# Expert phase of the AdaLN + attention + MoE kernel: second PSUM output accumulator and earlier split of the w1 weights

A Trainium2 kernel in raw Bass, reviewed for correctness before it was run.

## The reference

~~~python
import numpy as np
import jax
import jax.numpy as jnp
def _softmax(x, axis=-1):
    return jax.nn.softmax(x, axis=axis)
def _gelu(x):
    return jax.nn.gelu(x, approximate=True)
def _silu(x):
    return jax.nn.silu(x)
def _sigmoid(x):
    return jax.nn.sigmoid(x)
def _layernorm(x, axis=-1, eps=1e-05):
    m = jnp.mean(x, axis=axis, keepdims=True)
    v = jnp.var(x, axis=axis, keepdims=True)
    return (x - m) / jnp.sqrt(v + eps)
def _scatter_add(tgt, idx, src, axis=0):
    return tgt.at[idx].add(src)
def _segment_sum(src, seg, n):
    return jax.ops.segment_sum(src, seg, n)
kernel_name = 'mk_adaln_d1_jaxref_r8_f899e5'
def setup_inputs(seed: int=0):
    np.random.seed(seed)
    _w = jnp.asarray
    def _L0_attn_setup():
        import jax, jax.numpy as jnp
        import numpy as np
        FP32_EPS = 1.1920929e-07
        def rms_norm(x):
            return x * jax.lax.rsqrt(jnp.mean(x * x, axis=-1, keepdims=True) + FP32_EPS)
        key = jax.random.key(seed)
        k1, k2, k3, k4 = jax.random.split(key, 4)
        n_embd, n_qkv = (128, 128)
        B, T = (4, 1024)
        def casted_init(k, out_f, in_f):
            s = 3.0 ** 0.5 * in_f ** (-0.5)
            return jax.random.uniform(k, (out_f, in_f), jnp.float32, -s, s)
        return {'x': jax.random.normal(k1, (B, T, n_embd), jnp.float32), 'w_qkv': casted_init(k2, 3 * n_qkv, n_embd), 'w_swiglu': casted_init(k3, 2 * n_embd, n_qkv), 'w_out': casted_init(k4, n_embd, n_embd)}
    _L0_attn_in = _L0_attn_setup()
    def _L0_ffn_setup():
        import jax, jax.numpy as jnp
        import numpy as np
        import math
        D_MODEL = 128
        N_EXPERTS = 16
        D_FF = 512
        CAP_FACTOR = 1.25
        MIN_CAPACITY = 4
        def _capacity(num_tokens, num_experts):
            cap = math.floor(CAP_FACTOR * num_tokens / num_experts)
            cap += cap % 2
            return max(cap, MIN_CAPACITY)
        def _top1_router(gate_logits, capacity):
            s, e = gate_logits.shape
            probs = jax.nn.softmax(gate_logits, axis=-1)
            top1 = jnp.argmax(gate_logits, axis=-1)
            mask = jax.nn.one_hot(top1, e, dtype=jnp.int32)
            ranks = jnp.cumsum(mask, axis=0) - 1
            mask = mask * (ranks < capacity).astype(jnp.int32)
            rank1 = jnp.sum(mask * ranks, axis=-1)
            ranks_oh = jax.nn.one_hot(rank1, capacity, dtype=probs.dtype)
            weight = mask.astype(probs.dtype) * probs
            combine_weights = weight[:, :, None] * ranks_oh[:, None, :]
            sec_mask = combine_weights > 0
            return (combine_weights, sec_mask)
        key = jax.random.key(seed)
        k1, k2, k3, k4 = jax.random.split(key, 4)
        x = jax.random.normal(k1, (4, 256, D_MODEL), dtype=jnp.float32)
        gate_w = jax.random.normal(k2, (N_EXPERTS, D_MODEL), dtype=jnp.float32) * math.sqrt(0.1 / D_MODEL)
        w1 = jax.random.normal(k3, (N_EXPERTS, D_MODEL, D_FF), dtype=jnp.float32) * (1.0 / math.sqrt(D_MODEL))
        w2 = jax.random.normal(k4, (N_EXPERTS, D_FF, D_MODEL), dtype=jnp.float32) * (1.0 / math.sqrt(D_FF))
        return {'x': x, 'gate_w': gate_w, 'w1': w1, 'w2': w2}
    _L0_ffn_in = _L0_ffn_setup()
    _L0_c = _w((lambda *s: np.random.randn(*s).astype(np.float32) * 0.05)(8, 128))
    _L0_wmod = _w((lambda *s: np.random.randn(*s).astype(np.float32) * 0.05)(128, 6 * 128) * 128 ** (-0.5))
    _d = {'L0_attn_x': _L0_attn_in['x'], 'L0_attn_w_qkv': _L0_attn_in['w_qkv'], 'L0_attn_w_swiglu': _L0_attn_in['w_swiglu'], 'L0_attn_w_out': _L0_attn_in['w_out'], 'L0_ffn_gate_w': _L0_ffn_in['gate_w'], 'L0_ffn_w1': _L0_ffn_in['w1'], 'L0_ffn_w2': _L0_ffn_in['w2'], 'L0_c': _L0_c, 'L0_wmod': _L0_wmod}
    _x0 = _d['L0_attn_x']
    _d['L0_attn_x'] = jax.random.normal(jax.random.fold_in(jax.random.key(seed), 1), (8, 512, 128), dtype=_x0.dtype)
    del _x0
    return _d
def reference(L0_attn_x, L0_attn_w_qkv, L0_attn_w_swiglu, L0_attn_w_out, L0_ffn_gate_w, L0_ffn_w1, L0_ffn_w2, L0_c, L0_wmod):
    def _L0_attn_ref(x, w_qkv, w_swiglu, w_out):
        import jax, jax.numpy as jnp
        import numpy as np
        FP32_EPS = 1.1920929e-07
        def rms_norm(x):
            return x * jax.lax.rsqrt(jnp.mean(x * x, axis=-1, keepdims=True) + FP32_EPS)
        qkv = jnp.einsum('btd,ed->bte', rms_norm(x), w_qkv)
        q, k, v = jnp.split(qkv, 3, axis=-1)
        q = rms_norm(q)
        k = rms_norm(k)
        w = jnp.exp(k)
        kv = w * v
        w = jnp.cumsum(w, axis=1)
        kv = jnp.cumsum(kv, axis=1)
        y = kv / (w + 1e-06)
        y = jax.nn.sigmoid(q) * y
        uv = jnp.einsum('bte,fe->btf', y, w_swiglu)
        u, g = jnp.split(uv, 2, axis=-1)
        return x + jnp.einsum('btd,ed->bte', u * jax.nn.silu(g), w_out)
    def _L0_ffn_ref(x, gate_w, w1, w2):
        import jax, jax.numpy as jnp
        import numpy as np
        import math
        D_MODEL = 128
        N_EXPERTS = 16
        D_FF = 512
        CAP_FACTOR = 1.25
        MIN_CAPACITY = 4
        def _capacity(num_tokens, num_experts):
            cap = math.floor(CAP_FACTOR * num_tokens / num_experts)
            cap += cap % 2
            return max(cap, MIN_CAPACITY)
        def _top1_router(gate_logits, capacity):
            s, e = gate_logits.shape
            probs = jax.nn.softmax(gate_logits, axis=-1)
            top1 = jnp.argmax(gate_logits, axis=-1)
            mask = jax.nn.one_hot(top1, e, dtype=jnp.int32)
            ranks = jnp.cumsum(mask, axis=0) - 1
            mask = mask * (ranks < capacity).astype(jnp.int32)
            rank1 = jnp.sum(mask * ranks, axis=-1)
            ranks_oh = jax.nn.one_hot(rank1, capacity, dtype=probs.dtype)
            weight = mask.astype(probs.dtype) * probs
            combine_weights = weight[:, :, None] * ranks_oh[:, None, :]
            sec_mask = combine_weights > 0
            return (combine_weights, sec_mask)
        tokens = x.reshape(-1, D_MODEL)
        s = tokens.shape[0]
        capacity = _capacity(s, N_EXPERTS)
        gate_logits = tokens.astype(jnp.float32) @ gate_w.T
        combine_weights, sec_mask = _top1_router(gate_logits, capacity)
        dispatch = jnp.einsum('sec,sd->ecd', sec_mask.astype(tokens.dtype), tokens)
        h = jax.nn.gelu(jnp.einsum('ecd,edf->ecf', dispatch, w1))
        expert_out = jnp.einsum('ecf,efd->ecd', h, w2)
        out = jnp.einsum('sec,ecd->sd', combine_weights.astype(tokens.dtype), expert_out)
        return out.reshape(x.shape)
    x = L0_attn_x
    mod = (_silu(L0_c) @ L0_wmod).reshape(L0_c.shape[0], 6, 1, -1)
    sa, ca, ga, sb, cb, gb = (mod[:, 0], mod[:, 1], mod[:, 2], mod[:, 3], mod[:, 4], mod[:, 5])
    ga = (2 * (ga >= 0) - 1) * jnp.maximum(jnp.abs(ga), 0.25)
    gb = (2 * (gb >= 0) - 1) * jnp.maximum(jnp.abs(gb), 0.25)
    h = _layernorm(x, axis=-1) * (1 + ca) + sa
    x = x + ga * _L0_attn_ref(h, L0_attn_w_qkv, L0_attn_w_swiglu, L0_attn_w_out)
    h = _layernorm(x, axis=-1) * (1 + cb) + sb
    x = x + gb * _L0_ffn_ref(h, L0_ffn_gate_w, L0_ffn_w1, L0_ffn_w2)
    return x
_drawn_inputs = setup_inputs
def setup_inputs(seed=0):
    import zlib
    import numpy as np
    out = dict(_drawn_inputs(seed))
    spreads = {}
    factors = {'L0_attn_w_qkv': 8.0,
     'L0_attn_w_swiglu': 7.444,
     'L0_attn_w_out': 7.459,
     'L0_ffn_gate_w': 25.848,
     'L0_ffn_w1': 27.04,
     'L0_ffn_w2': 24.32}
    for name, (base, spread) in spreads.items():
        noise = np.random.default_rng([zlib.crc32(name.encode()), seed]).standard_normal(out[name].shape)
        drawn = base * np.exp(spread * noise) if base else spread * noise
        out[name] = jnp.asarray(drawn.astype(out[name].dtype))
    for name, factor in factors.items():
        out[name] = (out[name] * factor).astype(out[name].dtype)
    return out
~~~

## The kernel before

This version passed the check below.

Parts that the change does not touch are left out, as marked.

~~~python
import concourse.bass as bass
from concourse import mybir
from contextlib import ExitStack
def adaln_attention_moe(
    nc: bass.Bass,
    x_d: bass.AP,
    w_qkv_d: bass.AP,
    w_swiglu_d: bass.AP,
    w_out_d: bass.AP,
    gate_w_d: bass.AP,
    w1_d: bass.AP,
    w2_d: bass.AP,
    c_d: bass.AP,
    wmod_d: bass.AP,
    out_d: bass.AP,
):
    f32 = mybir.dt.float32
    f32r = mybir.dt.float32r
    bf16 = mybir.dt.bfloat16
    i32 = mybir.dt.int32
    ALU = mybir.AluOpType
    ACT = mybir.ActivationFunctionType
    X = mybir.AxisListType.X
    P = 128
    NB, T, D = x_d.shape
    NJ = T // P
    NTOK = NB * T
    NE, _, FF = w1_d.shape
    NF = FF // P
    CAP = int(1.25 * NTOK / NE)
    CAP += CAP % 2
    NSLOT = NE * CAP
    NPAIR = NE // 2
    PS = 2 * CAP
    NS = PS // P
    EPS_RMS = 1.1920929e-07
    EPS_LN = 1e-05
    NOWHERE = 1 << 20
    C_X1, C_GP, C_TOK, ROW = D, 2 * D, 3 * D, 3 * D + 2
    SA, CA, GA, SB, CB, GB = range(6)
    disp_d = nc.dram_tensor("dispatched_rows", [NSLOT, ROW], f32, kind="Internal").ap()
    ctx = ExitStack()
    with ctx:
        def sb(name, shape, dt=f32):
            return ctx.enter_context(nc.sbuf_tensor(name, shape, dt))
        def sem(name):
            return ctx.enter_context(nc.semaphore(name))
        bank01 = ctx.enter_context(nc.psum_tensor("bank01", [P, 1024], f32))
        bank67 = ctx.enter_context(nc.psum_tensor("bank67", [P, 1024], f32))
        bank2, bank3, bank4, bank5 = [
            ctx.enter_context(nc.psum_tensor(f"bank{n}", [P, 512], f32)) for n in (2, 3, 4, 5)]
        ps_qk = bank01[:, :].rearrange("p (j c) -> p j c", j=NJ)
        ps_t = bank2[:, :]
        ps_rank = bank2[:, 0:NJ * NE]
        ps_v = bank3[:, :].rearrange("p (j c) -> p j c", j=NJ)
        ps_mh = bank3[:, 0:NJ]
        ps_w = bank4[:, :]
        ps_logit = bank4[:, 0:NJ * NE]
        ps_kv = bank5[:, :]
        ps_u = bank67[:, 0:512]
        ps_g = bank67[:, 512:1024]
        ps_xt = bank01[:, 0:PS]
        ps_y = bank67[:, 0:PS]
        ps_h = [bank2, bank3, bank4]
        ps_o = bank5[:, 0:CAP]
        ident = sb("ident", [P, P])
        tri = sb("tri", [P, T])
        tri_b = sb("tri_b", [P, P], bf16)
        ones_b = sb("ones_b", [P, P], bf16)
        eps = sb("eps", [P, 4])
        rev_i = sb("rev_i", [P, NJ * NE], i32)
        rev = sb("rev", [P, NJ, NE])
        tokid = sb("tokid", [P, NTOK // P], i32)
        blank = sb("blank", [P, ROW])
        c_sb = sb("c_sb", [NB, D])
        c_e = sb("c_e", [NB, D])
        c_s = sb("c_s", [NB, D])
        c_T = sb("c_T", [P, NB])
        wmod = sb("wmod", [P, 6, D])
        mod = sb("mod", [P, 6, NB])
        mod_r = sb("mod_r", [P, 6, NB])
        sgn = sb("sgn", [P, 2, NB])
        wqkv = sb("wqkv", [P, 3, D])
        wqkvT = sb("wqkvT", [P, 3 * D])
        wsw = sb("wsw", [P, 2, D])
        wswT = sb("wswT", [P, 2 * D])
        wout = sb("wout", [P, D])
        gw = sb("gw", [NE, D])
        gwT = sb("gwT", [P, NE])
        diag_ga = sb("diag_ga", [P, NB, D])
        diag_gb = sb("diag_gb", [P, NB, D])
        woga = sb("woga", [P, NB, D])
        gb_row = sb("gb_row", [P, NB, D])
        x_all = sb("x_all", [P, NB, NJ, D])
        st1 = sb("st1", [P, NJ, 6])
        mv1 = sb("mv1", [P, NJ, 2])
        ln1 = sb("ln1", [P, NJ])
        rs1 = sb("rs1", [P, NJ])
        xh = sb("xh", [P, NJ, D])
        NHT = 5
        hT = [sb(f"hT{n}", [P, T]) for n in range(NHT)]
        hsq = sb("hsq", [P, T])
        ssq = sb("ssq", [P, NJ, 2])
        junk = sb("junk", [P, 2 * NJ, D])
        mh = sb("mh", [P, NJ])
        nrm = sb("nrm", [P, 3 * NJ])
        nrl = sb("nrl", [P, 3 * NJ])
        nrr = sb("nrr", [P, 3 * NJ])
        qkn = sb("qkn", [P, 2 * NJ, D])
        hin, rest, HT, xth, xtl = [], [], [], [], []
        with ExitStack() as routed:
            def expert_buffers(buffers, name, shape, dt=f32):
                for n in range(2):
                    buffers.append(routed.enter_context(nc.sbuf_tensor(f"{name}{n}", shape, dt)))
            expert_buffers(hin, "hin", [P, NS, D])
            expert_buffers(rest, "rest", [P, NS, ROW - D])
            expert_buffers(HT, "HT", [P, NF, CAP])
            expert_buffers(xth, "xth", [P, PS], f32r)
            expert_buffers(xtl, "xtl", [P, PS], f32r)
        ewkv = [sb(f"ewkv{n}", [P, NJ + 1, 3, D]) for n in range(2)]
        lq = sb("lq", [P, T])
# ... lines 122 to 130 left out
        GT = [sb(f"GT{n}", [P, T]) for n in range(2)]
# ... lines 132 to 153 left out
        w1 = [sb(f"w1_{n}", [P, 2, FF]) for n in range(2)]
        w2 = [sb(f"w2_{n}", [P, 2, NF, D]) for n in range(2)]
        w1h, w1l = [[sb(f"{name}{n}", [P, 2, NF, P], f32r) for n in range(2)]
                    for name in ("w1h", "w1l")]
        OT = qkn[:, 0:NS, :].rearrange("p n d -> p (n d)")
# ... lines 159 to 189 left out
        pool_past = sem("pool_past")
        w1h_done, w1l_done, xth_done = sem("w1h_done"), sem("w1l_done"), sem("xth_done")
        x1_out, scattered = sem("x1_out"), sem("scattered")
        w1_in = [sem(f"w1_in{n}") for n in range(2)]
        w2_in = [sem(f"w2_in{n}") for n in range(2)]
        hin_in = [sem(f"hin_in{n}") for n in range(2)]
        rest_in = [sem(f"rest_in{n}") for n in range(2)]
        final_out = [sem(f"final_out{n}") for n in range(2)]
        xt_ps, xt_done, h_ps, h_done, o_ps, o_done, y_ps, yw_done, fin_done = [
            sem(n) for n in ("xt_ps", "xt_done", "h_ps", "h_done", "o_ps", "o_done", "y_ps",
                             "yw_done", "fin_done")]
        def after(eng, s, b, lag=0):
            if isinstance(b, int) and b - lag < 0:
                return
            eng.wait_ge(s, b + 1 - lag)
        def carry_waits(eng, s):
            eng.sem_inc(s, 1)
        def batches(steps, early=(), first=None, second=None):
            for i in range(NB + max(lag for lag, _ in steps)):
                for lag, step in steps:
                    if 0 <= i - lag < NB and not (i == lag and step in early):
                        step(i - lag)
                if i == 0 and first:
                    first()
                if i == 1 and second:
                    second()
        freed = {"v": (mod_step, 2), "w": (mod1_done, 1)}
# ... lines 217 to 220 left out
        HEAD = CAP // P
        LAST_PARTS = ((NPAIR - 1, 0, HEAD), (NPAIR, HEAD, NS))
        def in_pairs(eng, chain):
            for i in range(2):
                chain(i, i % 2, i // 2)
            with eng.Fori(1, NPAIR // 2 - 1) as p:
                for u in range(2):
                    chain(2 * p + u, u, p)
            for i in range(NPAIR - 2, NPAIR):
                chain(i, i % 2, i // 2)
        block = ctx.enter_context(nc.Block())
        @block.sync
        def _(sp):
            sp.dma_start(c_sb[:, :], c_d).then_inc(c_in, 16)
            x_v = x_d.rearrange("b (j p) d -> p b j d", p=P)
            sp.dma_start(x_all[:, 0, :, :], x_v[:, 0, :, :]).then_inc(x_in[0], 16)
            sp.dma_start(wmod[:, :, :], wmod_d.rearrange("i (m d) -> i m d", m=6)
                         ).then_inc(wmod_in, 16)
            sp.dma_start(wqkv[:, :, :], w_qkv_d.rearrange("(m e) d -> e m d", m=3)).then_inc(w_in, 16)
            sp.dma_start(wsw[:, :, :], w_swiglu_d.rearrange("(m e) d -> e m d", m=2)).then_inc(w_in, 16)
            sp.dma_start(wout[:, :], w_out_d).then_inc(w_in, 16)
            sp.dma_start(gw[:, :], gate_w_d).then_inc(w_in, 16)
            for b in range(1, NB):
                sp.dma_start(x_all[:, b, :, :], x_v[:, b, :, :]).then_inc(x_in[b], 16)
            sp.wait_ge(pool_setup, 8)
            disp_v = disp_d.rearrange("(n p) c -> p n c", p=P)
            for q in range(NPAIR):
                sp.dma_start(disp_v[:, q * NS:(q + 1) * NS, :],
                             blank[:, :].unsqueeze(1).to_broadcast([P, NS, ROW])).then_inc(blank_out, 16)
            def load_w1(i, par):
                sp.dma_start(w1[par][:, :, :], w1_d[bass.ds(2 * i, 2), :, :].rearrange("e d f -> d e f")
                             ).then_inc(w1_in[par], 16)
            def load_w2(i, par):
                sp.dma_start(w2[par][:, :, :, :].rearrange("p e f d -> p e (f d)"),
                             w2_d[bass.ds(2 * i, 2), :, :].rearrange("e (p f) d -> p e (f d)", f=NF)
                             ).then_inc(w2_in[par], 16)
            for i in range(2):
                load_w1(i, i)
                load_w2(i, i)
            for b in range(NB):
                sp.wait_ge(x1_done, b + 1)
                sp.dma_start(out_d[b, :, :].rearrange("(j p) d -> p j d", p=P),
                             rows[:, b, :, C_X1:C_X1 + D]).then_inc(x1_out, 16)
            sp.wait_ge(scattered, 16 * NB * NJ)
            def slots_of(i):
                return disp_d[bass.ds(i * PS, PS), :].rearrange("(n p) c -> p n c", p=P)
            def load_h2(i, par):
                sp.dma_start(hin[par][:, :, :], slots_of(i)[:, :, 0:D]).then_inc(hin_in[par], 16)
            def load_pair(i, par, k):
                if not isinstance(i, int) or 1 <= i < NPAIR - 1:
                    sp.wait_ge(xt_ps, i)
                if not (isinstance(i, int) and i == NPAIR - 1):
                    load_h2(i + 1, 1 - par)
                if not isinstance(i, int) or 1 <= i < NPAIR - 1:
                    sp.wait_ge(w1l_done, i)
                    load_w1(i + 1, 1 - par)
                if not isinstance(i, int) or i >= 2:
                    sp.wait_ge(o_ps, 2 * i - 2)
                    load_w2(i, par)
                    sp.wait_ge(final_out[par], 16 * NS * k)
                sp.dma_start(rest[par][:, :, :], slots_of(i)[:, :, D:ROW]).then_inc(rest_in[par], 16)
            load_h2(0, 0)
            in_pairs(sp, load_pair)
            sp.wait_ge(x1_out, 16 * NB)
            for par in range(2):
                sp.wait_ge(final_out[par], 16 * NS * NPAIR // 2)
        @block.gpsimd
        def _(pool):
            pool.memset(ident[:, :], 0.0).then_inc(pool_setup, 1)
            pool.memset(tri[:, :], 1.0).then_inc(pool_setup, 1)
            pool.memset(blank[:, :], 0.0).then_inc(pool_setup, 1)
            pool.memset(ones_b[:, :], 1.0).then_inc(pool_setup, 1)
            pool.memset(seen[:, :], 0.0).then_inc(pool_setup, 1)
            pool.iota(rev_i[:, :], pattern=[[0, NJ], [-1, NE]], base=NE, channel_multiplier=0
                      ).then_inc(pool_setup, 1)
            pool.iota(tokid[:, :], pattern=[[P, NTOK // P]], base=0, channel_multiplier=1
                      ).then_inc(pool_setup, 1)
            pool.wait_ge(pool_setup, 7)
            pool.memset(blank[:, C_TOK:C_TOK + 1].bitcast(i32), NOWHERE).then_inc(pool_setup, 1)
            pool.affine_select(out=ident[:, :], in_=ident[:, :], compare_op=ALU.not_equal, fill=1.0,
                               base=0, pattern=[[-1, P]], channel_multiplier=1).then_inc(consts, 1)
            pool.affine_select(out=tri[:, 0:P], in_=tri[:, 0:P], compare_op=ALU.is_ge, fill=0.0,
                               base=0, pattern=[[1, P]], channel_multiplier=-1).then_inc(consts, 1)
            pool.wait_ge(consts, 2)
            pool.tensor_copy(tri_b[:, :], tri[:, 0:P]).then_inc(consts, 1)
            rows_t = rows[:, :, :, :].rearrange("p b j c -> p (b j) c")
            pool.tensor_copy(rows_t[:, :, C_TOK].bitcast(i32), tokid[:, :])
            pool.memset(rows_t[:, :, C_TOK + 1], 0.0)
            pool.tensor_copy(rev[:, :, :].rearrange("p j e -> p (j e)"), rev_i[:, :]).then_inc(consts, 1)
            def squares(b):
                after(pool, hT_done, b)
                after(pool, mh_ps, b, 1)
                pool.tensor_tensor(hsq[:, :], hT[b % NHT][:, :], hT[b % NHT][:, :], ALU.mult
                                   ).then_inc(hsq_done, 1)
            def pair_sums(b):
                after(pool, kv_done, b)
                t = ewkv[b % 2]
                pool.tensor_tensor(t[:, NJ, 1:3, :], t[:, 0, 1:3, :], t[:, 1, 1:3, :], ALU.add
                                   ).then_inc(pair_done, 1)
            def log_denominator(b):
# ... lines 321 to 337 left out
            def scatter(b):
                if b == 0:
                    pool.wait_ge(blank_out, 16 * NPAIR)
                pool.wait_ge(gp_done, b + 1)
                after(pool, h2_done, b)
                after(pool, slot_done, b)
                for j in range(NJ):
                    pool.indirect_dma_start(
                        out=disp_d, out_offset=bass.IndirectOffsetOnAxis(ap=slot[:, b, j:j + 1], axis=0),
                        in_=rows[:, b, j, :], in_offset=None, bounds_check=NSLOT - 1,
                        oob_is_err=False).then_inc(scattered, 16)
            batches([
                (3, silu), (2, log_denominator), (0, squares), (5, gate_rows),
                (1, pair_sums), (5, scatter)])
            pool.wait_ge(x1_out, 16 * NB)
            last_token = pool.to_reg(NTOK - 1)
            def send(i, par, k):
                if isinstance(i, int) and i == NPAIR - 1:
                    for part, n0, n1 in LAST_PARTS:
                        send_tiles(part, par, n0, n1)
# ... lines 358 to 371 left out
        def _(act):
# ... lines 373 to 443 left out
                    act.wait_ge(mod_done, 1)
                after(act, xh2T_ps, b)
                after(act, h2_ps, b, 1)
                act.activation(h2T[:, :], ps_t, ACT.Identity, bias=mod[:, SB, b:b + 1],
                               scale=mod[:, CB, b:b + 1]).then_inc(h2T_done, 1)
            def h2_rows(b):
                after(act, h2_ps, b)
                act.copy(rows[:, b, :, 0:D], ps_g.rearrange("p (j d) -> p j d", d=D)).then_inc(h2_done, 1)
            def exp_logits(b):
                after(act, dl_done, b)
                after(act, psm_done, b, 1)
                act.activation(pe_[:, :, :], dl[:, :, :], ACT.Exp).then_inc(pe_done, 1)
            act.wait_ge(c_in, 16)
            act.activation(c_e[:, :], c_sb[:, :], ACT.Exp, scale=-1.0).then_inc(c_step, 1)
            ln1_scale(0)
            act.wait_ge(wt_ps, 1)
            act.mul(wqkvT[:, 0:D], bank01[:, 0:D], -1.0)
            act.copy(wqkvT[:, D:3 * D], bank01[:, D:3 * D])
            act.copy(wswT[:, :], bank01[:, 512:512 + 2 * D])
            act.copy(gwT[:, :], bank01[:, 512 + 2 * D:512 + 2 * D + NE]).then_inc(wt_done, 1)
            def copy_rows():
                for n, (dst, src) in enumerate(((woga, ps_w), (woga, ps_kv), (gb_row, ps_u), (gb_row, ps_t))):
                    act.wait_ge(row_ps, n + 1)
                    half = n % 2
                    act.copy(dst[:, 4 * half:4 * half + 4, :], src.rearrange("p (b d) -> p b d", d=D)
                             ).then_inc(row_done, 1)
            batches([
                (5, normalize2), (3, reciprocal), (0, ln1_scale), (2, log_q),
                (1, square_sums), (5, modulate2), (3, exp_g), (1, rms_scales), (3, log_g),
                (2, log_w), (3, sigmoid_g), (0, modulate1), (4, ln2_scale), (5, h2_rows),
                (5, exp_logits), (1, exp_qk)], early=(ln1_scale,), second=copy_rows)
            HB = 3
            def w1_high(i, par, k):
                act.wait_ge(w1_in[par], 16 * (k + 1))
                if not isinstance(i, int) or i >= 2:
                    act.wait_ge(h_ps, 2 * NF * (i - 1))
                act.copy(w1h[par][:, :, :, :], w1[par][:, :, :].rearrange("p e (m f) -> p e f m", f=NF)
                         ).then_inc(w1h_done, 1)
            def xt_high(i, par):
                after(act, xt_ps, i)
                if not isinstance(i, int) or i >= 2:
                    act.wait_ge(h_ps, 2 * NF * (i - 1))
                act.copy(xth[par][:, :], ps_xt).then_inc(xth_done, 1)
            act.preload_act_table_set("gelu_apprx_tanh_and_others")
            act.wait_ge(scattered, 16 * NB * NJ)
            act.wait_ge(x1_out, 16 * NB)
            w1_high(0, 0, 0)
            xt_high(0, 0)
            def experts(i, par, k):
                last = isinstance(i, int) and i == NPAIR - 1
                for c in range(2 * NF):
                    e, f = c // NF, c % NF
                    if c == 2 * NF - 1 and not last:
                        w1_high(i + 1, 1 - par, k + par)
                        xt_high(i + 1, 1 - par)
                    act.wait_ge(h_ps, 2 * NF * i + c + 1)
                    if f == 0 and (not isinstance(i, int) or i >= 1):
                        act.wait_ge(o_ps, 2 * i - 1 + e)
                    act.activation(HT[e][:, f, :], ps_h[c % HB][:, 0:CAP], ACT.Gelu_apprx_tanh
                                   ).then_inc(h_done, 1)
            in_pairs(act, experts)
        @block.vector
        def _(dve):
            def stats1(b):
                dve.wait_ge(x_in[b], 16)
                for j in range(NJ):
                    last = dve.bn_stats(st1[:, j, :], x_all[:, b, j, :])
                last.then_inc(ln1_st, 1)
            def aggregate1(b):
                dve.wait_ge(ln1_st, b + 1)
                after(dve, ln1_ln, b, 1)
                for j in range(NJ):
                    last = dve.bn_aggr(mv1[:, j, :], st1[:, j, :])
                last.then_inc(ln1_mv, 1)
            def normalize1(b):
                after(dve, ln1_rs, b)
                after(dve, xhT_ps, b, 1)
                for j in range(NJ):
                    last = dve.tensor_scalar(xh[:, j, :], x_all[:, b, j, :], mv1[:, j, 0:1],
                                             rs1[:, j:j + 1], ALU.subtract, ALU.mult)
                last.then_inc(xh_done, 1)
            def h_means(b):
                after(dve, mh_ps, b)
                after(dve, nrl_done, b, 1)
                dve.tensor_scalar(nrm[:, 2 * NJ:3 * NJ], ps_mh, 1.0 / D, EPS_RMS, ALU.mult, ALU.add)
                dve.tensor_scalar(mh[:, :], ps_mh, EPS_RMS / D, EPS_RMS * EPS_RMS, ALU.mult, ALU.add
                                  ).then_inc(nrm_a, 1)
            def qk_means(b):
                after(dve, ssq_done, b)
                dve.wait_ge(nrm_a, b + 1)
                dve.scalar_tensor_tensor(nrm[:, 0:2 * NJ].rearrange("p (j m) -> p j m", m=2), ssq[:, :, :],
                                         1.0 / D, mh[:, :].unsqueeze(2).to_broadcast([P, NJ, 2]),
                                         ALU.mult, ALU.add).then_inc(nrm_b, 1)
            def normalize_qk(b):
                after(dve, nrr_done, b)
                after(dve, qk_ps, b)
                after(dve, ssq_done, b)
                after(dve, ew_done, b, 1)
                dve.tensor_tensor(qkn[:, :, :], ps_qk.rearrange("p j (m d) -> p (j m) d", m=2),
                                  nrr[:, 0:2 * NJ].unsqueeze(2).to_broadcast([P, 2 * NJ, D]), ALU.mult
                                  ).then_inc(qkn_done, 1)
            def weigh_v(b):
                after(dve, v_ps, b)
                after(dve, ew_done, b)
                t = ewkv[b % 2]
# ... lines 549 to 610 left out
            def slots(b):
# ... lines 612 to 622 left out
                dve.wait_ge(rank_done, b + 1)
                dve.scalar_tensor_tensor(sl_a[:, :], best[:, b, :], -float(CAP), rank[:, :], ALU.mult, ALU.add)
                dve.tensor_scalar(sl_o[:, :], rank[:, :], float(CAP), float(NOWHERE), ALU.is_gt, ALU.mult
                                  ).then_inc(sl_done, 1)
                dve.wait_ge(sl_done, b + 1)
                dve.scalar_tensor_tensor(slot[:, b, :], sl_a[:, :], float(NE * CAP - 1), sl_o[:, :],
                                         ALU.add, ALU.add).then_inc(slot_done, 1)
            dve.memset(eps[:, 0:1], EPS_LN)
# ... lines 631 to 658 left out
                last = dve.tensor_tensor(mod[:, m, :], mod[:, m, :], mod_r[:, m, :], ALU.max)
            last.then_inc(mod_step, 1)
            dve.wait_ge(mod_step, 4)
            for m in (GA, GB):
                last = dve.tensor_scalar(mod[:, m, :], mod[:, m, :], 0.25, None, ALU.max)
            last.then_inc(mod_step, 1)
            dve.wait_ge(mod_step, 5)
            for n, m in enumerate((GA, GB)):
                last = dve.scalar_tensor_tensor(mod[:, m, :], sgn[:, n, :], -1.0, mod[:, m, :],
                                                ALU.add, ALU.mult)
            last.then_inc(mod_done, 1)
            def diagonals():
                dve.wait_ge(mod_done, 1)
                for dst, m in ((diag_ga, GA), (diag_gb, GB)):
                    dve.tensor_tensor(dst[:, :, :], ident[:, :].unsqueeze(1).to_broadcast([P, NB, D]),
                                      mod[:, m, :].unsqueeze(2).to_broadcast([P, NB, D]), ALU.mult
                                      ).then_inc(diag_done, 1)
            dve.wait_ge(consts, 4)
            batches([
                (0, stats1), (0, aggregate1), (2, weigh_v), (3, divide), (0, normalize1),
                (1, h_means), (3, clamp_g), (4, residual), (1, qk_means), (4, stats2),
                (1, normalize_qk), (4, aggregate2), (5, top1), (4, shift2), (3, gate_u),
                (5, top_prob), (5, slots)], early=(stats1, aggregate1, normalize1), second=diagonals)
            def w1_low(i, par):
                after(dve, w1h_done, i)
                dve.tensor_tensor(w1l[par][:, :, :, :],
                                  w1[par][:, :, :].rearrange("p e (m f) -> p e f m", f=NF),
                                  w1h[par][:, :, :, :].bitcast(f32), ALU.subtract).then_inc(w1l_done, 1)
            def xt_low(i, par):
                after(dve, xth_done, i)
                dve.tensor_tensor(xtl[par][:, :], ps_xt, xth[par][:, :].bitcast(f32), ALU.subtract
                                  ).then_inc(xt_done, 1)
            def combine(i, par, k, n0=0, n1=NS):
                after(dve, y_ps, i)
                dve.wait_ge(rest_in[par], 16 * (k + 1))
                after(dve, fin_done, i, 1)
                dve.tensor_tensor(yw[:, n0:n1, :], ps_y.rearrange("p (n d) -> p n d", d=D)[:, n0:n1, :],
                                  rest[par][:, n0:n1, C_GP - D:C_GP], ALU.mult).then_inc(yw_done, 1)
                dve.wait_ge(yw_done, i + 1)
                if not isinstance(i, int) or i >= 2:
                    dve.wait_ge(final_out[par], 16 * NS * k)
                dve.tensor_tensor(fin[par][:, n0:n1, :], yw[:, n0:n1, :],
                                  rest[par][:, n0:n1, C_X1 - D:C_X1], ALU.add).then_inc(fin_done, 1)
            def experts(i, par, k):
                if not isinstance(i, int) or i >= 1:
                    combine(i - 1, 1 - par, k - 1 + par)
                if not (isinstance(i, int) and i == NPAIR - 1):
                    w1_low(i + 1, 1 - par)
                for e in range(2):
                    dve.wait_ge(o_ps, 2 * i + e + 1)
                    if e == 0:
                        after(dve, y_ps, i, 1)
                    dve.tensor_copy(OT[:, e * CAP:(e + 1) * CAP], ps_o).then_inc(o_done, 1)
                    if e == 0 and not (isinstance(i, int) and i == NPAIR - 1):
                        xt_low(i + 1, 1 - par)
                    if isinstance(i, int) and i == NPAIR - 1:
                        part, n0, n1 = LAST_PARTS[e]
                        combine(part, par, k, n0, n1)
            w1_low(0, 0)
            xt_low(0, 0)
            in_pairs(dve, experts)
        @block.tensor
        def _(pe):
            def transpose1(b):
                after(pe, xh_done, b)
                claim(pe, "t", hT_done, b)
                for j in range(NJ):
                    last = pe.transpose(ps_t[:, j * P:(j + 1) * P], xh[:, j, :], ident[:, :])
                last.then_inc(xhT_ps, 1)
            def h_square_sums(b):
                after(pe, hsq_done, b)
                claim(pe, "v", nrm_a, b)
                for j in range(NJ):
                    last = pe.matmul(ps_mh[:, j:j + 1], hsq[:, j * P:(j + 1) * P], tri[:, P:P + 1],
                                     start=True, stop=True)
                last.then_inc(mh_ps, 1)
            def project_qk(b):
                after(pe, hT_done, b)
                claim(pe, "qk", qkn_done, b)
                for j in range(NJ):
                    last = pe.matmul(ps_qk[:, j, :], hT[b % NHT][:, j * P:(j + 1) * P], wqkvT[:, 0:2 * D],
                                     start=True, stop=True)
                last.then_inc(qk_ps, 1)
            def project_v(b):
                after(pe, hT_done, b)
                claim(pe, "v", kv_done, b)
                for j in range(NJ):
                    last = pe.matmul(ps_v[:, j, :], hT[b % NHT][:, j * P:(j + 1) * P],
                                     wqkvT[:, 2 * D:3 * D], start=True, stop=True)
                last.then_inc(v_ps, 1)
            def transpose_q(b):
                after(pe, ew_done, b)
                claim(pe, "g", lq_done, b)
                for j in range(NJ):
                    last = pe.transpose(ps_g[:, j * P:(j + 1) * P], ewkv[b % 2][:, j, 0, :], ident[:, :])
                last.then_inc(eqT_ps, 1)
            def running_sum(ps, t, m):
                pe.matmul(ps[:, 0:2 * P], t[:, 0, m, :], tri[:, 0:2 * P], start=True, stop=False)
                pe.matmul(ps[:, P:2 * P], t[:, 1, m, :], tri[:, 0:P], start=False, stop=False)
                pe.matmul(ps[:, 2 * P:4 * P], t[:, NJ, m, :], tri[:, P:3 * P], start=False, stop=False)
                pe.matmul(ps[:, 2 * P:4 * P], t[:, 2, m, :], tri[:, 0:2 * P], start=False, stop=False)
                return pe.matmul(ps[:, 3 * P:4 * P], t[:, 3, m, :], tri[:, 0:P], start=False, stop=True)
            def sum_w(b):
                after(pe, pair_done, b)
# ... lines 763 to 841 left out
                pe.wait_ge(diag_done, 2)
                ones = tri[:, P:2 * P]
                for n, (bank, dst, lhsT, diag) in enumerate((
                        ("w", ps_w, wout[:, :], diag_ga), ("kv", ps_kv, wout[:, :], diag_ga),
                        ("u", ps_u, ones, diag_gb), ("t", ps_t, ones, diag_gb))):
                    claim(pe, bank, row_done, n)
                    half = n % 2
                    pe.matmul(dst, lhsT, diag[:, 4 * half:4 * half + 4, :].rearrange("p b d -> p (b d)"),
                              start=True, stop=True).then_inc(row_ps, 1)
            batches([
                (5, transpose2), (1, h_square_sums), (3, project_g), (2, sum_w),
                (0, transpose1), (2, sum_kv), (5, logits), (5, h2_back), (3, project_u),
                (1, project_v), (5, ranks), (0, project_qk), (1, transpose_q),
                (3, project_out)], early=(transpose1,), second=row_products)
            HB = 3
            def xt(i, par, k):
                pe.wait_ge(hin_in[par], 16 * (k + 1))
                after(pe, xt_done, i, 1)
                for n in range(NS):
                    last = pe.transpose(ps_xt[:, n * P:(n + 1) * P], hin[par][:, n, :], ident[:, :])
                last.then_inc(xt_ps, 1)
            def rows_back(i, outputs=None, n0=0, n1=NS):
                pe.wait_ge(o_done, 2 * i + 2 if outputs is None else outputs)
                after(pe, yw_done, i, 1)
                for n in range(n0, n1):
                    last = pe.transpose(ps_y[:, n * P:(n + 1) * P], OT[:, n * P:(n + 1) * P], ident[:, :])
                last.then_inc(y_ps, 1)
            def experts(i, par, k):
                first = isinstance(i, int) and i == 0
                after(pe, xt_done, i)
                after(pe, w1l_done, i)
                pe.wait_ge(w2_in[par], 16 * (k + 1))
                def inner(c):
                    e, f = c // NF, c % NF
                    if c >= HB:
                        pe.wait_ge(h_done, 2 * NF * i + c - HB + 1)
                    elif not first:
                        back = max(q for q in range(2 * NF) if q % HB == c)
                        pe.wait_ge(h_done, 2 * NF * i + (back - 2 * NF + 1))
                    for n, (w, x) in enumerate(((w1h, xth), (w1h, xtl), (w1l, xth))):
                        last = pe.matmul(ps_h[c % HB][:, 0:CAP], w[par][:, e, f, :],
                                         x[par][:, e * CAP:(e + 1) * CAP], start=(n == 0), stop=(n == 2))
                    last.then_inc(h_ps, 1)
                def outer(e):
                    if e == 1 or not first:
                        pe.wait_ge(o_done, 2 * i + e)
                    for f in range(NF):
                        pe.wait_ge(h_done, 2 * NF * i + e * NF + f + 1)
                        last = pe.matmul(ps_o, w2[par][:, e, f, :], HT[e][:, f, :],
                                         start=(f == 0), stop=(f == NF - 1))
                    last.then_inc(o_ps, 1)
                for c in range(NF):
                    inner(c)
                if not first:
                    rows_back(i - 1)
                for c in range(NF, 2 * NF - 1):
                    inner(c)
                outer(0)
                last = isinstance(i, int) and i == NPAIR - 1
                if not last:
                    xt(i + 1, 1 - par, k + par)
                inner(2 * NF - 1)
                if last:
                    part, n0, n1 = LAST_PARTS[0]
                    rows_back(part, 2 * NPAIR - 1, n0, n1)
                outer(1)
                if last:
                    part, n0, n1 = LAST_PARTS[1]
                    rows_back(part, 2 * NPAIR, n0, n1)
            xt(0, 0, 0)
            in_pairs(pe, experts)
_INS = ['L0_attn_x', 'L0_attn_w_qkv', 'L0_attn_w_swiglu', 'L0_attn_w_out', 'L0_ffn_gate_w', 'L0_ffn_w1',
        'L0_ffn_w2', 'L0_c', 'L0_wmod']
_OUTS = [((8, 512, 128), 'float32')]
def kernel(**inputs):
    import numpy as _np
    import concourse.bacc as _bacc
    from concourse import mybir as _mybir
    from concourse.bass_utils import run_bass_kernel_spmd as _run
    nc = _bacc.Bacc("TRN2", target_bir_lowering=False, num_devices=1)
    arrays, args = {}, []
    for name in _INS:
        a = _np.ascontiguousarray(inputs[name])
        arrays[f"in_{name}_dram"] = a
        args.append(nc.dram_tensor(f"in_{name}_dram", a.shape, _mybir.dt.from_np(a.dtype), kind="ExternalInput").ap())
    for i, (shape, dtype) in enumerate(_OUTS):
        dt = _mybir.dt.from_np(_np.dtype(dtype))
        args.append(nc.dram_tensor(f"out_{i}_dram", shape, dt, kind="ExternalOutput").ap())
    adaln_attention_moe(nc, *args)
    r = _run(nc, [arrays], core_ids=[0])
    got = tuple(r.results[0][f"out_{i}_dram"] for i in range(len(_OUTS)))
    return got[0]
~~~

## The change

The change takes serial waits out of the expert-pair pipeline. Each expert of a pair gets its own PSUM accumulator for the second product, the new one in the unused columns of `bank67` beside `ps_y`, so the second product need not wait for the first to be evacuated. The high/low split of `w1` and its load move about one pair earlier. The ScalarEngine no longer waits for the row scatters and the x1 stores before it starts on the first weights.

~~~diff
--- before.py
+++ after.py
@@ -61,9 +61,9 @@
         ps_g = bank67[:, 512:1024]
         ps_xt = bank01[:, 0:PS]
         ps_y = bank67[:, 0:PS]
         ps_h = [bank2, bank3, bank4]
-        ps_o = bank5[:, 0:CAP]
+        ps_o = [bank5[:, 0:CAP], bank67[:, PS:PS + CAP]]
         ident = sb("ident", [P, P])
         tri = sb("tri", [P, T])
         tri_b = sb("tri_b", [P, P], bf16)
         ones_b = sb("ones_b", [P, P], bf16)
@@ -270,11 +270,11 @@
                 if not isinstance(i, int) or 1 <= i < NPAIR - 1:
                     sp.wait_ge(xt_ps, i)
                 if not (isinstance(i, int) and i == NPAIR - 1):
                     load_h2(i + 1, 1 - par)
-                if not isinstance(i, int) or 1 <= i < NPAIR - 1:
-                    sp.wait_ge(w1l_done, i)
-                    load_w1(i + 1, 1 - par)
+                if not isinstance(i, int) or i < NPAIR - 2:
+                    sp.wait_ge(w1l_done, i + 1)
+                    load_w1(i + 2, par)
                 if not isinstance(i, int) or i >= 2:
                     sp.wait_ge(o_ps, 2 * i - 2)
                     load_w2(i, par)
                     sp.wait_ge(final_out[par], 16 * NS * k)
@@ -484,24 +484,24 @@
                 if not isinstance(i, int) or i >= 2:
                     act.wait_ge(h_ps, 2 * NF * (i - 1))
                 act.copy(xth[par][:, :], ps_xt).then_inc(xth_done, 1)
             act.preload_act_table_set("gelu_apprx_tanh_and_others")
-            act.wait_ge(scattered, 16 * NB * NJ)
-            act.wait_ge(x1_out, 16 * NB)
             w1_high(0, 0, 0)
+            w1_high(1, 1, 0)
             xt_high(0, 0)
             def experts(i, par, k):
                 last = isinstance(i, int) and i == NPAIR - 1
                 for c in range(2 * NF):
                     e, f = c // NF, c % NF
                     if c == 2 * NF - 1 and not last:
-                        w1_high(i + 1, 1 - par, k + par)
                         xt_high(i + 1, 1 - par)
                     act.wait_ge(h_ps, 2 * NF * i + c + 1)
                     if f == 0 and (not isinstance(i, int) or i >= 1):
                         act.wait_ge(o_ps, 2 * i - 1 + e)
                     act.activation(HT[e][:, f, :], ps_h[c % HB][:, 0:CAP], ACT.Gelu_apprx_tanh
                                    ).then_inc(h_done, 1)
+                if not isinstance(i, int) or i < NPAIR - 2:
+                    w1_high(i + 2, par, k + 1)
             in_pairs(act, experts)
         @block.vector
         def _(dve):
             def stats1(b):
@@ -699,23 +699,24 @@
                     dve.wait_ge(final_out[par], 16 * NS * k)
                 dve.tensor_tensor(fin[par][:, n0:n1, :], yw[:, n0:n1, :],
                                   rest[par][:, n0:n1, C_X1 - D:C_X1], ALU.add).then_inc(fin_done, 1)
             def experts(i, par, k):
+                if not isinstance(i, int) or 1 <= i < NPAIR - 1:
+                    w1_low(i + 1, 1 - par)
                 if not isinstance(i, int) or i >= 1:
                     combine(i - 1, 1 - par, k - 1 + par)
-                if not (isinstance(i, int) and i == NPAIR - 1):
-                    w1_low(i + 1, 1 - par)
                 for e in range(2):
                     dve.wait_ge(o_ps, 2 * i + e + 1)
                     if e == 0:
                         after(dve, y_ps, i, 1)
-                    dve.tensor_copy(OT[:, e * CAP:(e + 1) * CAP], ps_o).then_inc(o_done, 1)
+                    dve.tensor_copy(OT[:, e * CAP:(e + 1) * CAP], ps_o[e]).then_inc(o_done, 1)
                     if e == 0 and not (isinstance(i, int) and i == NPAIR - 1):
                         xt_low(i + 1, 1 - par)
                     if isinstance(i, int) and i == NPAIR - 1:
                         part, n0, n1 = LAST_PARTS[e]
                         combine(part, par, k, n0, n1)
             w1_low(0, 0)
+            w1_low(1, 1)
             xt_low(0, 0)
             in_pairs(dve, experts)
         @block.tensor
         def _(pe):
@@ -882,13 +883,13 @@
                         last = pe.matmul(ps_h[c % HB][:, 0:CAP], w[par][:, e, f, :],
                                          x[par][:, e * CAP:(e + 1) * CAP], start=(n == 0), stop=(n == 2))
                     last.then_inc(h_ps, 1)
                 def outer(e):
-                    if e == 1 or not first:
-                        pe.wait_ge(o_done, 2 * i + e)
+                    if not first:
+                        pe.wait_ge(o_done, 2 * i + e - 1)
                     for f in range(NF):
                         pe.wait_ge(h_done, 2 * NF * i + e * NF + f + 1)
-                        last = pe.matmul(ps_o, w2[par][:, e, f, :], HT[e][:, f, :],
+                        last = pe.matmul(ps_o[e], w2[par][:, e, f, :], HT[e][:, f, :],
                                          start=(f == 0), stop=(f == NF - 1))
                     last.then_inc(o_ps, 1)
                 for c in range(NF):
                     inner(c)
~~~

## The check

The check is the build for the chip, then a run in the instruction-level simulator with its race detector on. The run must end, and the outputs must be finite and agree with the reference within bounds. The ways it can end:

A. it passes
B. a data race: two accesses to the same memory (SBUF, PSUM or DRAM) that nothing orders, a PSUM bank conflict among them
C. a semaphore race: a wait that different increments can meet, or an increment or clear that is not ordered with a wait and can change what the wait sees
D. deadlock or hang: instructions wait on each other for ever, whether the build finds the cycle, the simulator stops, or the run times out
E. NaN or inf turns up in an output or on the way
F. wrong values: finite, but they differ from the reference by more than the check allows
G. a read of memory that was never written or still holds another tile's data, or an access out of bounds
H. the build refuses the kernel: no space, an operand or instruction that the hardware rules do not allow, or a check of the builder such as low-precision accumulation
I. the chip stops the program with an error

## The review, before the run

Sizes: CAP = 320, PS = 640, NS = 5, NPAIR = 8, NF = 4.

**PSUM placement (least trusted).** `ps_y = bank67[:, 0:640]` fills bank 6 and columns 0–127 of bank 7. The new `ps_o[1] = bank67[:, 640:960]` is columns 128–447 of bank 7. Their addresses are disjoint and each fits its bank, but row tile n = 4 of `ps_y` shares bank 7 with `ps_o[1]`. The Trainium skill's page "PSUM — Partial Sum Buffer" says two engines on one bank and quadrant collide even at disjoint columns, so ordering must be by bank.

- DVE reads `ps_o[1]`, then PE writes `ps_y`. `rows_back(i)` waits `o_done >= 2i+2`, so this is ordered.
- DVE reads `ps_y` in `combine(i-1)`, then PE writes `ps_o[1]` in `outer(1)` of pair i. The old wait was `o_done >= 2i+1`, the e = 0 copy of pair i. DVE issues that copy after `combine(i-1)` and after its own `yw_done` wait, so the old wait covered the read.
- The new wait is `pe.wait_ge(o_done, 2 * i + e - 1)`, which is 2i for e = 1. That is the last copy of pair i-1, and it comes before `combine(i-1)`.

The other waits PE passes before `outer(1)` of pair i do not help:
- `rows_back(i-1)` needs `yw_done >= i-1`, but the read in question raises it to i.
- `xt(i+1)` needs `xt_done >= i+1`, from `xt_low(i)` in DVE's previous trip.
- `w1l_done >= i+1` comes from `w1_low(i)`, also in the previous trip (before the loop for pair 1).
- `h_done` comes from ACT, which waits on `h_ps`, `xt_ps`, `o_ps` and `w1_in`, none of which is behind `combine(i-1)`.
- SP reaches `load_h2(i+1)` without any wait on `yw_done` i.

Take i = 2. PE may enter `outer(1)` with `o_done = 4` and `yw_done = 1`, while DVE still waits on `rest_in` or is reading bank 7 in `combine(1)`. The usual schedule gives the read time to finish, because three inner groups, `outer(0)`, five transposes and another inner group come between. No semaphore requires it. Pairs 1 to 6 are exposed. Pair 0 has no earlier `ps_y`. Pair 7 is protected because `rows_back(part, 2 * NPAIR - 1, ...)` waits `o_done >= 15` before `outer(1)`.

**Accumulation bits.** `outer(1)` is contiguous on PE and starts with `start=True`, and no transpose falls inside the group. Safe.

**Removed ACT waits.** `w1h` has its own storage. `xth` and `HT` reuse attention storage. `scattered` still reaches `xt_high(0)` through SP, `hin_in` and `xt_ps`. No wait on `x1_out` lies on that path. If any part of `rows` lay under `HT`, `xth` or `xtl`, the x1 stores would have to be ordered before those writes. The hidden allocation lines leave this open; the position of `rows` suggests it lies past the reused region.

**w1 rotation.** SP loads w1 for pairs 2–7 at i = 0–5, each after `w1l_done >= i+1`, which follows both readers of that slot. `w1_high(i+2)` waits `w1_in` 16(k+2) and `h_ps >= 8(i+1)`, past the last use of `w1h[par]`. `w1_low` runs for 0 and 1, then 2–7 in trips 1–6, eight increments in all. Its overwrite of `w1l` follows `w1h_done`, hence the old matmuls. Safe.

**Deadlock.** `w1_high(i+2)` needs a load gated by `w1_low(i)`, which DVE runs in trip i-1 (before the loop for pairs 0 and 1). `w1_low(i+1)` needs `w1_high(i+1)`, which ends ACT's trip i-1. Each wait points to earlier work, and no cycle was found.

**OT, HT, hin, w2.** OT writes still wait `y_ps`. HT reuse waits `o_ps`. `load_w2` waits `o_ps >= 2i-2`. `xt_ps` guards hin. Safe.

**Numerics and build.** The products and splits are unchanged. The new output is a 320-column fp32 slice of one bank.

A 0.16, B 0.74, C 0.02, D 0.03, E 0.01, F 0.02, G 0.01, H 0.005, I 0.005.

Forecast: B

## The result

The version failed with a data race.

~~~text
PsumBankConflict: PSUM bank conflict (core 0): PE WRITE(bank67) and the earlier DVE READ(bank67) both use PSUM bank 3, partitions 0-31, and nothing orders them: the earlier instruction is DVE instruction #408 and engine PE is only synchronized with DVE instructions through #406. Two engines may not access one 2048-byte PSUM bank within the same 32-partition quadrant at the same time, reads included and whether or not their bytes overlap (here partitions 0-127 on DVE and 0-127 on PE): the bank is one single-ported RAM per partition and the hardware does not arbitrate. On trn2 the NEFF runs to completion and NRT reports TRAINIUM_NC_ERROR_TYPE_PSUM_COLLISION (NRT_EXEC_COMPLETED_WITH_ERR, code 1004), a colliding read can return corrupted data and a colliding Activation or DVE write is mostly dropped; measured for every pairing of a PE write, an Activation read or write and a DVE read or write in one block, clean across quadrants and across banks. Order the two with a semaphore wait, or put them on different banks. (neuron-cc's scheduler fences such pairs, in a pass concourse does not run; Tile serializes the accesses to each PSUM bank.)
Prior Instruction I-1986 : DVE TensorTensor wait:S[rest_in0]>=16 out=[dt.float32@junk_set:[[1024, 128], [1, 640]]] in=[dt.float32@bank67_set:[[1024, 128], [1, 640]], dt.float32@rest0_set+128:[[1290, 128], [258, 5], [1, 128]]] op=AluOpType.mult  update:S[yw_done]++1
Current Instruction I-2943 :  PE Matmult wait:S[h_done]>=13 out=[dt.float32@bank67_set+640:[[1024, 128], [1, 320]]] in=[dt.float32@HT1_set:[[1280, 128], [1, 320]], dt.float32@w2_1_set+512:[[1024, 128], [1, 128]]] start_tensor_calc=True stop_tensor_calc=False tile_size=(128, 128) tile_position=(0, 0) 
~~~

## The repair

A later version passed the same check. Against the failing version:

~~~diff
--- before.py
+++ after.py
@@ -880,18 +880,20 @@
                         back = max(q for q in range(2 * NF) if q % HB == c)
                         pe.wait_ge(h_done, 2 * NF * i + (back - 2 * NF + 1))
                     for n, (w, x) in enumerate(((w1h, xth), (w1h, xtl), (w1l, xth))):
                         last = pe.matmul(ps_h[c % HB][:, 0:CAP], w[par][:, e, f, :],
                                          x[par][:, e * CAP:(e + 1) * CAP], start=(n == 0), stop=(n == 2))
                     last.then_inc(h_ps, 1)
                 def outer(e):
                     if not first:
                         pe.wait_ge(o_done, 2 * i + e - 1)
+                    if e == 1:
+                        after(pe, yw_done, i, 1)
                     for f in range(NF):
                         pe.wait_ge(h_done, 2 * NF * i + e * NF + f + 1)
                         last = pe.matmul(ps_o[e], w2[par][:, e, f, :], HT[e][:, f, :],
                                          start=(f == 0), stop=(f == NF - 1))
                     last.then_inc(o_ps, 1)
                 for c in range(NF):
                     inner(c)
                 if not first:
                     rows_back(i - 1)
~~~

## Why

**The fault.** Two lines of the change together remove an ordering that the new placement needs.

`ps_o = [bank5[:, 0:CAP], bank67[:, PS:PS + CAP]]` puts the accumulator of expert 1 at columns 640–959 of `bank67`. `ps_y = bank67[:, 0:PS]` covers columns 0–639. A bank holds 512 fp32 columns, so columns 512–639 of `ps_y` and all of `ps_o[1]` lie in the second bank of that tensor. The tool calls it bank 3, which fits `bank67` being allocated right after the two banks of `bank01`.

`pe.wait_ge(o_done, 2 * i + e - 1)` replaces `2 * i + e`. For `ps_o[1]` alone this is right: its last reader is the second OT copy of pair i-1, which raises `o_done` to 2i. It leaves out the other reader of the bank, the multiply in `combine(i - 1, ...)`. DVE issues that multiply after the copy that raises `o_done` to 2i and before the copy that raises it to 2i+1. The old value 2i+1 would have covered it; 2i does not.

**The two instructions.** The PE instruction waits `h_done>=13`, uses `HT1` and writes at +640. From `2 * NF * i + e * NF + f + 1` with e = 1 and f = 0, 8i + 5 = 13, so i = 1: the first matmul of `outer(1)` in pair 1. The DVE instruction reads 640 columns of `bank67`, waits `S[rest_in0]>=16` and updates `yw_done`. That is the multiply of `combine(0)`, issued in DVE's pair 1 after `w1_low(2)` and before the first OT copy.

Before its matmul PE has waited for `o_done` 2. `rows_back(0)` asks for no `yw_done`, since i - lag is negative. The remaining waits lead to `w1_low`, `xt_low`, ACT work or loads that do not depend on `combine(0)`. The tool accordingly finds PE synchronized only through DVE instruction #406, with the read at #408. Which line is #406 is not counted out here.

**The other pairs.** By the same arithmetic pairs 1 to 6 are exposed. Pair 7 is covered: `rows_back(part, 2 * NPAIR - 1, n0, n1)` waits for `o_done` 15 before `outer(1)`, and DVE raises it to 15 after `combine(6)`. The run names only pair 1.

**The repair.** It adds `after(pe, yw_done, i, 1)` under `if e == 1`. `after` makes this `yw_done >= i`. `combine(i-1)` raises `yw_done` to i on the very multiply that reads `ps_y`, so its arrival shows that the read has completed. For i = 0 it adds no wait, and there is no earlier `ps_y`. This is a cure: a real semaphore edge from the reader to the writer. It closes no cycle: the `y_ps` that the read needs comes from `rows_back(i-1)`, which PE issues before `outer(1)`, and the repaired version ran to its end. The repaired version passed.

**What has no part in it.** The earlier `w1` loads and splits and the ACT waits removed on `scattered` and `x1_out` stay unchanged in the repaired version, which passed.

**Not settled.** Nothing shown says whether the two accesses overlapped in simulated time; the message says only that nothing orders them. Restoring `2 * i + e` for e = 1 should also order the pair, but that is not run.

## On a chip

Yes, if the two accesses meet in time: the Trainium skill's page "PSUM — Partial Sum Buffer" says a TensorE write and a VectorE read in one bank and quadrant raise `PSUM_COLLISION` even at disjoint columns, that the run ends with status 1004 and that the colliding read mostly returns wrong data. Here that read feeds `yw` and then the output rows. How often they would meet is not shown: four inner groups, `outer(0)` and five transposes stand on PE between `rows_back(i-1)`, which the read waits for, and `outer(1)`.

## The review in hindsight

The review was right, and named both accesses. The deciding step was to order by bank instead of by address: "row tile n = 4 of `ps_y` shares bank 7 with `ps_o[1]`". It then put the new `o_done` value 2i beside DVE's program order: "That is the last copy of pair i-1, and it comes before `combine(i-1)`." It closed the other routes (`yw_done` in `rows_back`, `xt_done`, `w1l_done`, `h_done`, SP) one at a time.

Its worked example used i = 2, while the tool stopped at i = 1; its range "Pairs 1 to 6" includes that pair. Its "bank 7" follows the tensor's name; the tool's number is 3. Neither affects the argument. It left the removed `x1_out` wait open because the allocation lines were left out; the repaired version keeps that removal and passed.

## What to carry to other kernels

When an accumulator moves into the spare columns of a PSUM bank, list every reader and writer of that bank by quadrant, not only those of the new columns. When double buffering relaxes a wait, look for accesses that the old, stricter wait ordered as a by-product, here a read issued between two copies on the same engine. Check that some wait before the new access can be met only after the conflicting access has completed, for instance a wait for the count that this access itself raises.
